# A change to a kernel

A Trainium2 kernel in raw Bass. Each change is traced through the code before it is run; then its result is given, and at the end why.

## The inputs

The reference program's inputs, by name, type and shape:

~~~text
x: float32 [16, 56, 128]
ctx_1024: float32 [16, 1500, 128]
mask_BxSxS2_ik1: int32 [16, 56, 1500]
g_xattn: float32 [2]
g_ffn: float32 [2]
L0_xattn_Wq: float32 [128, 128]
L0_xattn_bq: float32 [128]
L0_xattn_Wk: float32 [128, 128]
L0_xattn_bk: float32 [128]
L0_xattn_Wv: float32 [128, 128]
L0_xattn_bv: float32 [128]
L0_xattn_Wo: float32 [128, 128]
L0_xattn_bo: float32 [128]
L0_ffn_gate_w: float32 [128, 8]
L0_ffn_w1: float32 [8, 128, 512]
L0_ffn_b1: float32 [8, 512]
L0_ffn_w2: float32 [8, 512, 128]
L0_ffn_b2: float32 [8, 128]
L1_xattn_wq_kernel: float32 [128, 128]
L1_xattn_wq_bias: float32 [128]
L1_xattn_wk_kernel: float32 [128, 128]
L1_xattn_wk_bias: float32 [128]
L1_xattn_wv_kernel: float32 [128, 128]
L1_xattn_wv_bias: float32 [128]
L1_xattn_wo_kernel: float32 [128, 128]
L1_xattn_wo_bias: float32 [128]
L1_ffn_gate_W: float32 [128, 8]
L1_ffn_W1: float32 [8, 128, 64]
L1_ffn_b1: float32 [8, 64]
L1_ffn_W2: float32 [8, 64, 128]
L1_ffn_b2: float32 [8, 128]
L1_ffn_Ws1: float32 [128, 64]
L1_ffn_bs1: float32 [64]
L1_ffn_Ws2: float32 [64, 128]
L1_ffn_bs2: float32 [128]
L1_ffn_route_scale: float32 []
~~~

## The kernel

This version passes the check below. Parts that the changes do not touch are left out, as marked.

~~~python
from contextlib import ExitStack
import concourse.bass as bass
from concourse import mybir
ALU = mybir.AluOpType
ACT = mybir.ActivationFunctionType
AX = mybir.AxisListType
F32 = mybir.dt.float32
F16 = mybir.dt.float16
I32 = mybir.dt.int32
LAYERS = 2
B, S, D, S2 = 16, 56, 128, 1500
H = 16
HD = D // H
PAIRS = H // 2
PR = 2 * HD
G = B // 2
T = 2 * S
NB = LAYERS * B
KT, KP = 12, 125
CH, CW = 3, 500
KPC = CW // KP
MASK0 = 3 * PR
SHIFT0 = MASK0 + S
ROWS = SHIFT0 + 2
RING = 4
NMAX = CH * PAIRS
MAXES_PER_KT = NMAX // KT
E_LAG = 3
AV_LAG = E_LAG + 2
QK_SCALE = 4.0
EXP_SCALE = 1.0 / (QK_SCALE * QK_SCALE * float(HD) ** 0.5)
BIG = 32768.0
EPS = 1e-5
E0, F0C = 8, 4
E1, F1 = 8, 64
NE = 8
COLS = {}
# ... lines 38 to 41 left out
    COLS[_name] = (_at, _at + _n)
    _at += _n
NCOLS = _at
BO, GX, GF, RS, NBC = 0, 2 * D, 2 * D + 2, 2 * D + 4, 2 * D + 5
def has_k(s):
    return -1 <= s <= NB - 2
def has_v(s):
    return 0 <= s <= NB - 1
def has_m(s):
    return 0 <= s <= NB - 1
def has_q(s):
    return s % 2 == 1 and -1 <= s <= NB - 3
def has_a(s):
    return s % 2 == 1 and 3 <= s <= NB + 1
def has_f(s):
    return s % 2 == 0 and 4 <= s <= NB + 2
def has_end(s):
    return s % 2 == 1 and 5 <= s <= NB + 3
def is_batch(n):
    return 0 <= n < NB
def layer_of(n):
    return n // B
def tile_at(kt, lag):
    return (1, kt - lag) if kt >= lag else (2, kt - lag + KT)
def kv_uses(s):
    uses = []
    if has_k(s):
        uses += [(2, "k0", 1), (4, "k1", 1), (6, "k2", 1)]
    if has_v(s):
        uses += [(8, "v0", 1), (9, "v1", 1), (10, "v2", 1)]
    return uses
def fh_uses(s):
    uses = []
    if has_q(s):
        uses += [(6, "qT", 2), (7, "q", 1)]
    if has_a(s):
        uses += [(10, "h0", 1), (11, "h1", 1)]
    if has_f(s) and layer_of(s - 3) == 0:
        uses += [(e - 2, f"h{e}", 1) for e in range(2, 8)]
    return uses
def fy_uses(s):
    uses = []
    if has_m(s - 1):
# ... lines 85 to 87 left out
    if is_batch(s - 2):
        uses.append((5, "sum", 1))
    if has_a(s):
        uses += [(7, "y", 1), (9, "xT", 1), (10, "lg", 1)]
    if has_f(s):
        uses += [(2, "gT", 1)] + [(8 + i, f"y{i}", 1) for i in range(4)]
    return sorted(uses, key=lambda u: u[0])
def issued_before(uses, s, kt):
    if kt > 0:
        return [(0, u[1]) for u in uses(s) if u[0] == kt - 1]
    return [(1, u[1]) for u in uses(s - 1) if u[0] == KT - 1]
def experts_of(i):
    e = 4 * (i // 2) + i % 2
    return e, e + 2
def before(uses, s, freed=False):
    return sum(u[2] if freed else 1 for t in range(-1, s) for u in uses(t))
def upto(uses, s, name, freed=False):
    n = before(uses, s, freed)
    for u in uses(s):
        n += u[2] if freed else 1
        if u[1] == name:
            return n
    raise KeyError((s, name))
def links(s):
    n = 0
    if has_m(s - 1):
        n += 2
    if has_q(s):
        n += 2
    if is_batch(s - 2):
# ... lines 118 to 124 left out
    return n
def b_total(n):
    return 48 * min(n + 1, B) + 64 * max(0, n + 1 - B)
class Step:
    def __init__(self, s0, turn=None, turns=1):
        self.s, self.turn, self.turns = s0, turn, turns
    def at(self, f):
        v = f(self.s)
        if self.turn is None:
            return v
        d = f(self.s + 2) - v
        assert all(f(self.s + 2 * i) == v + i * d for i in range(self.turns))
        return v + self.turn * d if d else v
PEELED_AND_LOOPS = [-1, 0, 1, 2, 3, 4, (5, 5), 15, 16, 17, 18, 19, 20, (21, 4), 29, 30, 31, 32, 33, 34, 35]
def run_steps(eng, step):
    for item in PEELED_AND_LOOPS:
        if isinstance(item, tuple):
            s0, turns = item
            with eng.Fori(0, turns) as turn:
                step(Step(s0, turn, turns))
                step(Step(s0 + 1, turn, turns))
        else:
            step(Step(item))
def build(nc, x, ctxT, mask, wpack, bqrow, bcast, wo, bvc, w1_0, w2_0, b2_0, w1_1, w2_1, b2_1, ws2, bs1, out):
    with ExitStack() as ctx:
        def sb(name, shape, dt=F32):
            return ctx.enter_context(nc.sbuf_tensor(name, shape, dt))
        def ps(name, shape):
            return ctx.enter_context(nc.psum_tensor(name, shape, F32))
        def sem(name):
            return ctx.enter_context(nc.semaphore(name))
        W = sb("W", [128, NCOLS])
        def w(name):
            a, b = COLS[name]
            return W[:, a:b]
# ... lines 160 to 172 left out
        ident = sb("ident", [128, 128])
        ident16 = sb("ident16", [128, 128], F16)
        sel = sb("sel", [128, 128])
        rowmask = sb("rowmask", [128, 4])
        headmask = sb("headmask", [128, 2, 2, S])
        bvm = sb("bvm", [128, LAYERS, 2, 2, S])
        ones = sb("ones", [128, T])
        before_me = sb("before_me", [T, NE, NE])
        mhalf = sb("mhalf", [T, 1])
        pick = sb("pick", [S, H, S], F16)
        X = sb("X", [T, G * D])
        C = sb("C", [128, 2, S2])
        khi = sb("khi", [128, S2], F16)
        klo = sb("klo", [128, S2], F16)
        kop = sb("kop", [128, 2, PAIRS, S2], F16)
        qmax = sb("qmax", [128, 2, PAIRS, 2, S], F16)
        qexp = sb("qexp", [128, 2, PAIRS, 2, S], F16)
        V = sb("V", [128, 2, KT, PAIRS, 32])
        P = sb("P", [128, RING, PAIRS * T])
        maskin = sb("maskin", [T, S2], I32)
        maskop = sb("maskop", [T, S2], F16)
        shift_rows = maskin[0:1, :].bitcast(F16).rearrange("a (i n) -> a i n", i=2)
        masksink = sb("masksink", [T, S2], F16)
        masksum = sb("masksum", [T, 1])
        keep = sb("keep", [T, 1])
        stq, mvq = sb("stq", [T, 6]), sb("mvq", [T, 2])
        stf, mvf = sb("stf", [T, 6]), sb("mvf", [T, 2])
        veq, rsq, rkq = sb("veq", [T, 1]), sb("rsq", [T, 1]), sb("rkq", [T, 1])
        vef, rsf = sb("vef", [T, 1]), sb("rsf", [T, 1])
        xnq = sb("xnq", [T, D])
        xnqT = sb("xnqT", [128, T])
        keepT = sb("keepT", [1, T])
        qhi = sb("qhi", [128, T], F16)
        qlo = sb("qlo", [128, T], F16)
        mx = sb("mx", [T, 2, CH, PAIRS])
        m8 = sb("m8", [T, PAIRS])
        cc = sb("cc", [T, 2, PAIRS], F16)
        ct = sb("ct", [2 * PAIRS, T], F16)
        OM = sb("OM", [128, 2, 2 * T])
        rden = sb("rden", [128, 2 * T])
        ON0 = sb("ON0", [128, 2 * T])
        ON = sb("ON", [128, 2, 2, 2, S])
# ... lines 215 to 227 left out
        HR = sb("HR", [128, E0 * F0C, T])
# ... lines 229 to 236 left out
        c_in = [sem("c_in0"), sem("c_in1")]
        mask_in = sem("mask_in")
        init_p = sem("init_p")
        init_v = sem("init_v")
# ... lines 241 to 243 left out
        init_dma = sem("init_dma")
        kop_in = [sem(f"kop_in{c}") for c in range(CH)]
        qmax_in = sem("qmax_in")
        qexp_in = [sem("qexp_in0"), sem("qexp_in1")]
        shift_in = sem("shift_in")
        mask_done, masksum_done, keep_done = sem("mask_done"), sem("masksum_done"), sem("keep_done")
        khi_done = sem("khi_done")
        kv_ready, kv_free = sem("kv_ready"), sem("kv_free")
# ... lines 252 to 254 left out
        av_done, o_free = sem("av_done"), sem("o_free")
        fh_ready, fh_free = sem("fh_ready"), sem("fh_free")
        fy_ready, fy_free = sem("fy_ready"), sem("fy_free")
        statq_done, rstdq_done, xnq_done = sem("statq_done"), sem("rstdq_done"), sem("xnq_done")
        statf_done, rstdf_done, xnf_done = sem("statf_done"), sem("rstdf_done"), sem("xnf_done")
        on_done = sem("on_done")
        logit_done, gexp_done, gate_done = sem("logit_done"), sem("gexp_done"), sem("gate_done")
        gelu_done = sem("gelu_done")
        x_done = sem("x_done")
        dve_link, pool_link = sem("dve_link"), sem("pool_link")
        stored = sem("stored")
        passed = sem("passed")
        block = ctx.enter_context(nc.Block())
        def apart(eng):
            eng.sem_inc(passed, 1)
        def groups(f):
            return lambda s: sum(f(t) for t in range(-1, s))
        q_count, a_count, f_count = groups(has_q), groups(has_a), groups(has_f)
        def mask_count(s):
            return sum(has_q(t) and t + 1 >= B for t in range(-1, s))
        @block.sync
        def _(sp):
            sp.dma_start(W[:, :], wpack).then_inc(w_in, 16)
            sp.dma_start(C[:, 0, :], ctxT[0]).then_inc(c_in[0], 16)
            sp.dma_start(X[:, :].rearrange("t (g d) -> t g d", g=G),
                         x.rearrange("(g t) d -> t g d", g=G)).then_inc(x_in, 16)
            sp.dma_start(bq_row[:, :], bqrow).then_inc(w_in, 16)
            sp.dma_start(bc[:, :], bcast.partition_broadcast(128)).then_inc(w_in, 16)
            sp.wait_ge(init_v, 1)
            sp.wait_ge(init_p, 5)
            for b in range(2):
                sp.dma_start(kop[MASK0:SHIFT0, b, :, :],
                             maskop[0:S, :].unsqueeze(1).broadcast_to([S, PAIRS, S2])).then_inc(init_dma, 16)
                for i in range(2):
                    sp.dma_start(kop[SHIFT0 + i:SHIFT0 + i + 1, b, :, :],
                                 shift_rows[:, i:i + 1, :].broadcast_to([1, PAIRS, S2])).then_inc(init_dma, 16)
                sp.dma_start(qmax[MASK0:SHIFT0, b, :, :, :],
                             pick[:, :, :].rearrange("s (p j) q -> s p j q", j=2)).then_inc(init_dma, 16)
            def late_loads():
# ... lines 294 to 301 left out
                sp.dma_start(w2a[:, :, :, :], w2_0.rearrange("e (c f) d -> f e c d", c=F0C)).then_inc(f_in, 16)
                sp.dma_start(w1b[:, :, :], w1_1.rearrange("e d f -> d e f")).then_inc(f_in, 16)
                sp.dma_start(w2b[:, :, :], w2_1.rearrange("(c e) f d -> (e f) c d", e=2)).then_inc(f_in, 16)
                sp.dma_start(b2x[0:NE, 0, :], b2_0).then_inc(f_in, 16)
                sp.dma_start(b2x[:, 1, :], b2_1).then_inc(f_in, 16)
                sp.dma_start(ws2b[:, :], ws2).then_inc(f_in, 16)
                sp.dma_start(bs1b[:, :], bs1).then_inc(f_in, 16)
                sp.wait_ge(init_dma, 128)
                sp.dma_start(maskin[:, :], mask[0]).then_inc(mask_in, 16)
            def key_chunk(st, ahead, c):
                n, cols = st.s + ahead, slice(c * CW, (c + 1) * CW)
                dst = n % 2
                sp.wait_ge(kv_free, st.at(lambda s: upto(kv_uses, s + ahead - 1, f"k{c}", True)))
                apart(sp)
                if n >= 2:
                    sp.wait_ge(st_ready, st.at(lambda s: 2 * (KT * (s + ahead - 2) + KPC * (c + 1))))
                    apart(sp)
                if n >= B and c == 0 and n % 2 == 0:
                    sp.wait_ge(mask_done, st.at(lambda s: mask_count(s) + 1))
                    apart(sp)
                for row, part in ((0, khi), (PR, klo), (2 * PR, khi)):
                    sp.dma_start(kop[row:row + PR, dst, :, cols], part[:, cols]).then_inc(kop_in[c], 16)
                if n >= B:
                    half = S * (n % 2)
                    sp.dma_start(kop[MASK0:SHIFT0, dst, :, cols],
                                 maskop[half:half + S, cols].unsqueeze(1).broadcast_to([S, PAIRS, CW])
                                 ).then_inc(kop_in[c], 16)
            def step(st):
                s = st.s
                if has_m(s - 1):
                    sp.wait_ge(fy_free, st.at(lambda s: upto(fy_uses, s, "ct", True)))
                    apart(sp)
                    sp.dma_start(qexp[SHIFT0:ROWS, (s - 1) % 2, :, :, :].rearrange("r p j q -> r (p j q)"),
                                 ct[:, :]).then_inc(shift_in, 16)
                if has_k(s - 1):
                    key_chunk(st, 0, 2)
                if has_m(s):
                    if s == 0:
                        sp.wait_ge(init_dma, 128)
                    sp.wait_ge(qmax_in, st.at(lambda s: 96 * (s + 1)))
                    apart(sp)
                    if is_batch(s - 2):
                        sp.wait_ge(st_ready, st.at(lambda s: 2 * KT * (s - 1)))
                        apart(sp)
                    sp.dma_start(qexp[0:SHIFT0, s % 2, :, :, :], qmax[0:SHIFT0, s % 2, :, :, :]).then_inc(qexp_in[s % 2], 16)
                if s == 0:
                    late_loads()
                if has_k(s):
                    key_chunk(st, 1, 0)
                    if has_q(s):
                        sp.wait_ge(fh_free, st.at(lambda s: upto(fh_uses, s, "q", True)))
                        apart(sp)
                    if s >= 1:
                        sp.wait_ge(mx_ready, st.at(lambda s: NMAX * s))
                        apart(sp)
                        sp.wait_ge(qexp_in[(s - 1) % 2], st.at(lambda s: 16 * ((s - 1) // 2 + 1)))
                        apart(sp)
                    half = S * ((s + 1) % 2)
                    for row, part in ((0, qhi), (PR, qhi), (2 * PR, qlo)):
                        for j in range(2):
                            sp.dma_start(qmax[row + HD * j:row + HD * (j + 1), (s + 1) % 2, :, j, :],
                                         part[64 * j:64 * (j + 1), half:half + S]).then_inc(qmax_in, 16)
                if s % 2 == 0 and B <= s <= NB - 4:
                    group = st.at(lambda s: (s + 2 - B) // 2)
                    sp.wait_ge(mask_done, st.at(mask_count))
                    apart(sp)
                    src = mask[group] if isinstance(group, int) else mask[bass.ds(group, 1)].rearrange("a t k -> (a t) k")
                    sp.dma_start(maskin[:, :], src).then_inc(mask_in, 16)
                if has_k(s):
                    key_chunk(st, 1, 1)
                if 0 <= s <= NB - 3:
                    sp.wait_ge(kv_ready, st.at(lambda s: upto(kv_uses, s, "v2")))
                    apart(sp)
                    if st.turn is None:
                        src = ctxT[(s + 2) % B]
                    else:
                        src = ctxT[bass.ds(st.at(lambda s: s + 2 - (B if st.s >= B else 0)) & (B - 1), 1)].rearrange("a d k -> (a d) k")
                    sp.dma_start(C[:, s % 2, :], src).then_inc(c_in[s % 2], 16)
            run_steps(sp, step)
            sp.wait_ge(x_done, 2 * G)
            sp.dma_start(out.rearrange("(g t) d -> t g d", g=G),
                         X[:, :].rearrange("t (g d) -> t g d", g=G)).then_inc(stored, 16)
            sp.wait_ge(stored, 16)
        @block.gpsimd
        def _(pool):
            nc.gpsimd.memset(shift_rows[:, 0, :], -BIG).then_inc(init_p, 1)
            nc.gpsimd.memset(shift_rows[:, 1, :], -1.0).then_inc(init_p, 1)
            nc.gpsimd.memset(maskop[:, :], 0.0).then_inc(init_p, 1)
            nc.gpsimd.memset(pick[:, :, :], 0.0).then_inc(init_p, 1)
            pool.wait_ge(init_p, 4)
            nc.gpsimd.affine_select(out=pick[:, :, :], in_=pick[:, :, :], compare_op=ALU.not_equal, fill=BIG,
                                    base=0, pattern=[[0, H], [-1, S]], channel_multiplier=1).then_inc(init_p, 1)
            nc.gpsimd.memset(ident[:, :], 0.0).then_inc(init_p, 1)
            nc.gpsimd.memset(ident16[:, :], 0.0).then_inc(init_p, 1)
            nc.gpsimd.memset(sel[:, :], 0.0).then_inc(init_p, 1)
            nc.gpsimd.memset(before_me[:, :, :], 1.0).then_inc(init_p, 1)
            nc.gpsimd.memset(mhalf[:, :], -0.5).then_inc(init_p, 1)
            nc.gpsimd.memset(keep[:, :], 1.0).then_inc(init_p, 1)
            pool.wait_ge(init_p, 11)
            for m in (ident, ident16):
                nc.gpsimd.affine_select(out=m[:, :], in_=m[:, :], compare_op=ALU.not_equal, fill=1.0,
                                        base=0, pattern=[[-1, 128]], channel_multiplier=1).then_inc(init_p, 1)
            nc.gpsimd.affine_select(out=sel[:, :].rearrange("p (g i) -> p g i", g=4),
                                    in_=sel[:, :].rearrange("p (g i) -> p g i", g=4),
                                    compare_op=ALU.not_equal, fill=1.0, base=-PR,
                                    pattern=[[-32, 4], [0, 32]], channel_multiplier=1).then_inc(init_p, 1)
            nc.gpsimd.affine_select(out=before_me[:, :, :], in_=before_me[:, :, :], compare_op=ALU.is_gt, fill=0.0,
                                    base=0, pattern=[[1, NE], [-1, NE]], channel_multiplier=0).then_inc(init_p, 1)
            linked = [0]
            def link(ins):
                linked[0] += 1
                ins.then_inc(pool_link, 1)
            def pool_links(s):
                return sum(2 * has_q(t) + has_a(t) for t in range(-1, s))
            def step(st):
                s = st.s
                if has_q(s) and s + 1 >= B:
                    pool.wait_ge(mask_in, st.at(lambda s: 16 * (mask_count(s) + 1)))
                    apart(pool)
                    for c in range(CH):
                        pool.wait_ge(kop_in[c], st.at(b_total))
                        apart(pool)
                    if s + 1 > B:
                        pool.wait_ge(masksum_done, st.at(mask_count))
                        apart(pool)
                    nc.gpsimd.tensor_scalar(maskop[:, :], maskin[:, :], 0, -BIG, ALU.is_equal, ALU.mult
                                            ).then_inc(mask_done, 1)
                if has_q(s):
                    pool.wait_ge(statq_done, st.at(lambda s: q_count(s) + 1))
                    apart(pool)
                    nc.gpsimd.tensor_scalar(veq[:, :], mvq[:, 1:2], EPS, None, ALU.add).then_inc(pool_link, 1)
                    pool.wait_ge(pool_link, st.at(lambda s: pool_links(s) + 1))
                    nc.gpsimd.tensor_tensor(rsq[:, :], veq[:, :], mhalf[:, :], ALU.pow).then_inc(pool_link, 1)
                    pool.wait_ge(pool_link, st.at(lambda s: pool_links(s) + 2))
                    if s + 1 >= B:
                        pool.wait_ge(keep_done, st.at(lambda s: mask_count(s) + 1))
                    nc.gpsimd.tensor_tensor(rkq[:, :], rsq[:, :], keep[:, :], ALU.mult).then_inc(rstdq_done, 1)
                if has_a(s):
                    n = 2 * has_q(s) + 1
                    pool.wait_ge(statf_done, st.at(lambda s: a_count(s) + 1))
                    apart(pool)
                    nc.gpsimd.tensor_scalar(vef[:, :], mvf[:, 1:2], EPS, None, ALU.add).then_inc(pool_link, 1)
                    pool.wait_ge(pool_link, st.at(lambda s: pool_links(s) + n))
                    nc.gpsimd.tensor_tensor(rsf[:, :], vef[:, :], mhalf[:, :], ALU.pow).then_inc(rstdf_done, 1)
            run_steps(pool, step)
        @block.scalar
        def _(act):
            act.wait_ge(w_in, 48)
            nc.scalar.activation(gains[:, :], bc[:, GX:GX + 4], ACT.Tanh).then_inc(init_a, 1)
            act.wait_ge(init_v, 7)
            def exps(st, kt):
                back, tile = tile_at(kt, E_LAG)
                if not is_batch(st.s - back):
                    return
                slot = tile % RING
                for h in range(2):
                    act.wait_ge(st_ready, st.at(lambda s: 2 * (KT * (s - back) + tile) + h + 1))
                    if h == 0 and (st.s > back or tile >= RING):
                        act.wait_ge(av_done, st.at(lambda s: KT * (s - back) + tile - RING + 1))
                    nc.scalar.activation(P[0:KP, slot, h * 4 * T:(h + 1) * 4 * T], pST[0:KP, h, 0:4 * T], ACT.Exp,
                                         scale=EXP_SCALE).then_inc(exp_done, 1)
            def step(st):
                s = st.s
                for kt in range(KT):
                    exps(st, kt)
                    for use in [u[1] for u in kv_uses(s) if u[0] == kt]:
                        c = int(use[1])
                        act.wait_ge(kv_ready, st.at(lambda s: upto(kv_uses, s, use)))
                        if use[0] == "k":
                            if s >= 0:
                                act.wait_ge(kop_in[c], st.at(b_total))
                            nc.scalar.activation(khi[:, c * CW:(c + 1) * CW], pKV[:, 0:CW], ACT.Identity,
                                                 bias=w(f"bk{layer_of(s + 1)}"), scale=1.0).then_inc(khi_done, 1)
                        else:
                            if s >= 2:
                                act.wait_ge(av_done, st.at(lambda s: KT * (s - 1)))
                            nc.scalar.activation(
                                V[0:KP, s % 2, 4 * c:4 * c + 4, :, 0:PR].rearrange("k t p i -> k (t p) i"),
                                pKV[0:KP, :].rearrange("k (m i) -> k m i", i=PR), ACT.Copy).then_inc(kv_free, 1)
                    if kt == 4 and has_q(s) and s + 1 >= B:
                        act.wait_ge(mask_done, st.at(lambda s: mask_count(s) + 1))
                        nc.scalar.activation(masksink[:, :], maskop[:, :], ACT.Copy, accum_out=masksum[:, :]
                                             ).then_inc(masksum_done, 1)
                    if kt == 11 and has_a(s):
                        act.wait_ge(logit_done, st.at(lambda s: a_count(s) + 1))
                        if layer_of(s - 2) == 0:
                            nc.scalar.activation(ge[:, :], lg[:, :], ACT.Exp, bias=lneg[:, :], scale=1.0,
                                                 accum_out=gse[:, :]).then_inc(gexp_done, 1)
                        else:
                            nc.scalar.activation(ge[:, :], lg[:, :], ACT.Exp, scale=-1.0).then_inc(gexp_done, 1)
                    if kt == 7 and has_f(s):
                        act.wait_ge(fh_free, st.at(lambda s: before(fh_uses, s + 1, True)))
                        if layer_of(s - 3) == 0:
                            nc.scalar.activation(HR[:, :, :], HR[:, :, :], ACT.Gelu).then_inc(gelu_done, 2)
                        else:
                            nc.scalar.activation(HR[:, 0:4, :], HR[:, 0:4, :], ACT.Gelu).then_inc(gelu_done, 1)
                            nc.scalar.activation(HR[0:F1, 4, :], HR[0:F1, 4, :], ACT.Gelu).then_inc(gelu_done, 1)
            run_steps(act, step)
        @block.vector
        def _(dve):
            nc.vector.memset(qmax[:, :, :, :, :].rearrange("p b r j q -> p (b r j q)"), 0.0).then_inc(init_v, 1)
            dve.wait_ge(w_in, 48)
            for l in range(LAYERS):
                a = COLS[f"wq{l}"][0]
                nc.vector.tensor_scalar(W[:, a:a + 2 * D], W[:, a:a + 2 * D], QK_SCALE, None, ALU.mult).then_inc(init_v, 1)
            a = COLS["bk0"][0]
            nc.vector.tensor_scalar(W[:, a:a + 2], W[:, a:a + 2], QK_SCALE, None, ALU.mult).then_inc(init_v, 1)
            nc.vector.tensor_scalar(bq_row[:, :], bq_row[:, :], QK_SCALE, None, ALU.mult).then_inc(init_v, 1)
            Vf = V[:, :, :, :, :].rearrange("k b t p i -> k (b t p) i")
            nc.vector.memset(Vf[:, :, PR:PR + 1], 1.0).then_inc(init_v, 1)
# ... lines 512 to 517 left out
            def late_constants():
# ... lines 519 to 526 left out
                for j in range(2):
                    for l in range(LAYERS):
                        for r in range(2):
                            nc.vector.tensor_scalar(bvm[:, l, r, j, :], ones[:, 0:S], rowmask[:, j:j + 1],
                                                    bvE[:, l, r:r + 1], ALU.mult, ALU.mult).then_inc(init_l, 1)
                    nc.vector.tensor_scalar(headmask[:, :, j, :], ones[:, :].rearrange("p (r q) -> p r q", r=2),
                                            rowmask[:, j:j + 1], rowmask[:, 2:3], ALU.mult, ALU.add).then_inc(init_l, 1)
                for l in range(LAYERS):
                    nc.vector.tensor_scalar(tbo[:, l, :], bc[0:T, BO + l * D:BO + (l + 1) * D], gains[0:T, l:l + 1], None,
                                            ALU.mult).then_inc(init_l, 1)
                dve.wait_ge(init_l, 17)
                dve.wait_ge(f_in, 16 * 8)
            def links_before(s):
                return sum(links(t) for t in range(-1, s))
            def step(st):
                s = st.s
                linked = [0]
                def link(ins, alone=False):
                    linked[0] += 1
                    k = linked[0]
                    ins.then_inc(dve_link, 1)
                    dve.wait_ge(dve_link, st.at(lambda s: links_before(s) + k))
                    if alone:
                        apart(dve)
                def xg(f):
                    v = st.at(lambda s: D * (f(s) % G))
                    return X[:, bass.ds(v, D)] if st.turn is not None else X[:, v:v + D]
                def ready(sem_, uses, back, name):
                    dve.wait_ge(sem_, st.at(lambda s: upto(uses, s - back, name)))
                def freed(sem_, uses, back, name):
                    dve.wait_ge(sem_, st.at(lambda s: upto(uses, s - back, name, True)))
                def low_parts(back, use):
                    c, n = int(use[1]), s - back + 1
                    dve.wait_ge(khi_done, st.at(lambda s: CH * (s - back + 1) + c + 1))
                    nc.vector.scalar_tensor_tensor(
                        out=klo[:, c * CW:(c + 1) * CW], in0=pKV[:, 0:CW], scalar=w(f"bk{layer_of(n)}"),
                        in1=khi[:, c * CW:(c + 1) * CW], op0=ALU.add, op1=ALU.subtract).then_inc(kv_free, 1)
                def hidden(back, use):
# ... lines 565 to 575 left out
                    else:
                        nc.vector.tensor_scalar(HR[0:F1, 4, :], pFH[0:F1, 0:T], bs1b[:, 0:1], None, ALU.add
                                                ).then_inc(fh_free, 1)
                def from_fh(back, use):
                    if use == "qT":
                        ready(fh_ready, fh_uses, back, use)
                        nc.vector.tensor_copy(xnqT[:, :], pFH[:, 0:T]).then_inc(fh_free, 1)
                        nc.vector.tensor_copy(keepT[:, :], pFH[0:1, 128:128 + T]).then_inc(fh_free, 1)
                    elif use == "q":
                        ready(fh_ready, fh_uses, back, use)
                        if s > 0:
                            dve.wait_ge(qmax_in, st.at(lambda s: 96 * (s + 1)))
                        link(nc.vector.tensor_copy(qhi[:, :], pFH[:, 0:T]))
                        nc.vector.tensor_tensor(qlo[:, :], pFH[:, 0:T], qhi[:, :], ALU.subtract).then_inc(fh_free, 1)
                    else:
                        hidden(back, use)
                def from_fy(back, use):
                    ready(fy_ready, fy_uses, back, use)
                    l = layer_of(s - back - 2)
                    if use == "ct":
                        if s > 1:
                            dve.wait_ge(shift_in, st.at(lambda s: 16 * (s - 1)))
                        nc.vector.tensor_copy(ct[:, :], pFY[0:2 * PAIRS, 0:T // 2].bitcast(F16)).then_inc(fy_free, 1)
                    elif use == "sum":
                        nc.vector.reciprocal(rden[:, :], pFY[:, 0:2 * T]).then_inc(fy_free, 1)
                        freed(fy_free, fy_uses, back, use)
                        link(nc.vector.tensor_tensor(ON0[:, :], OM[:, s % 2, :], rden[:, :], ALU.mult))
                        nc.vector.tensor_tensor(ON[:, :, :, s % 2, :].rearrange("p r j q -> p (r j) q"),
                                                ON0[:, :].rearrange("p (n q) -> p n q", q=S),
                                                bvm[:, l, :, :, :].rearrange("p r j q -> p (r j) q"),
                                                ALU.add).then_inc(on_done, 1)
                    elif use == "y":
                        nc.vector.scalar_tensor_tensor(out=XF0[:, :], in0=pFY[0:T, 0:D], scalar=gains[0:T, l:l + 1],
                                                       in1=xg(lambda s: (s - 3) // 2), op0=ALU.mult, op1=ALU.add
                                                       ).then_inc(fy_free, 1)
                        freed(fy_free, fy_uses, back, use)
                        link(nc.vector.tensor_tensor(XF[:, :], XF0[:, :], tbo[:, l, :], ALU.add))
                        link(nc.vector.bn_stats(stf[:, :], XF[:, :]), alone=True)
                        nc.vector.bn_aggr(mvf[:, :], stf[:, :]).then_inc(statf_done, 1)
                    elif use == "xT":
                        nc.vector.tensor_copy(xnfT[:, :], pFY[:, 0:T]).then_inc(fy_free, 1)
                    elif use == "lg":
                        nc.vector.tensor_copy(lg[:, :], pFY[0:T, 0:NE]).then_inc(fy_free, 1)
                        freed(fy_free, fy_uses, back, use)
                        if l == 0:
                            link(nc.vector.tensor_reduce(lmax[:, :], lg[:, :], AX.X, ALU.max))
                        nc.vector.tensor_scalar(lneg[:, :], lmax[:, :] if l == 0 else lg[:, 0:1], -1.0, None,
                                                ALU.mult).then_inc(logit_done, 1)
                    elif use == "gT":
                        nc.vector.tensor_copy(gateT[:, :], pFY[0:NE + 1, 0:T]).then_inc(fy_free, 1)
                    elif use == "yb":
                        l = layer_of(s - 4)
                        nc.vector.tensor_tensor(acc[:, 0, :], pFY[0:T, 0:D], acc[:, 1, :], ALU.add).then_inc(fy_free, 1)
                        freed(fy_free, fy_uses, back, use)
                        nc.vector.scalar_tensor_tensor(out=xg(lambda s: (s - 5) // 2), in0=acc[:, 0, :],
                                                       scalar=gains[0:T, 2 + l:3 + l], in1=XF[:, :],
                                                       op0=ALU.mult, op1=ALU.add).then_inc(x_done, 1)
                    else:
                        for j, e in enumerate(experts_of(int(use[1]))):
                            y = pFY[0:T, j * D:(j + 1) * D]
                            if e == 0:
                                ins = nc.vector.tensor_scalar(acc[:, 0, :], y, gate[:, 0:1], None, ALU.mult)
                            else:
                                ins = nc.vector.scalar_tensor_tensor(out=acc[:, j, :], in0=y, scalar=gate[:, e:e + 1],
                                                                     in1=acc[:, 1 - j, :], op0=ALU.mult, op1=ALU.add)
                            if j:
                                ins.then_inc(fy_free, 1)
                                freed(fy_free, fy_uses, back, use)
                            else:
                                link(ins)
                def shares():
                    dve.wait_ge(gexp_done, st.at(lambda s: a_count(s)))
                    if layer_of(s - 3) == 0:
                        link(nc.vector.reciprocal(g1[:, 0:1], gse[:, :]))
                        link(nc.vector.tensor_scalar(gp[:, :], ge[:, :], g1[:, 0:1], None, ALU.mult))
                    else:
                        link(nc.vector.tensor_scalar(g1[:, :], ge[:, :], 1.0, None, ALU.add))
                        link(nc.vector.reciprocal(g2[:, :], g1[:, :]))
                        link(nc.vector.tensor_scalar(gp[:, :], g2[:, :], bc[0:T, RS:RS + 1], None, ALU.mult))
                    pj = gp[:, :].unsqueeze(1).broadcast_to([T, NE, NE])
                    pe_ = gp[:, :].unsqueeze(2).broadcast_to([T, NE, NE])
                    nc.vector.tensor_tensor(ggt[:, :, :], pj, pe_, ALU.is_gt)
                    link(nc.vector.tensor_tensor(geq[:, :, :], pj, pe_, ALU.is_equal))
                    link(nc.vector.tensor_tensor(gel[:, :, :], geq[:, :, :], before_me[:, :, :], ALU.mult))
                    link(nc.vector.tensor_tensor(grk[:, :, :], gel[:, :, :], ggt[:, :, :], ALU.add))
                    link(nc.vector.tensor_reduce(rank[:, :], grk[:, :, :], AX.X, ALU.add))
                    link(nc.vector.scalar_tensor_tensor(out=gsp[:, :], in0=rank[:, :], scalar=1.5, in1=gp[:, :],
                                                        op0=ALU.is_lt, op1=ALU.mult))
                    link(nc.vector.tensor_reduce(gden[:, :], gsp[:, :], AX.X, ALU.add))
                    link(nc.vector.reciprocal(grd[:, :], gden[:, :]))
                    nc.vector.tensor_scalar(gate[:, 0:NE], gsp[:, :], grd[:, :], None, ALU.mult).then_inc(gate_done, 1)
                if s == 1:
                    late_constants()
                for kt in range(KT):
                    if kt == 0 and has_m(s - 1):
                        dve.wait_ge(max_done, st.at(lambda s: NMAX * s))
                        link(nc.vector.tensor_reduce(m8[:, :], mx[:, (s - 1) % 2, :, :].rearrange("t c p -> t p c"), AX.X, ALU.max))
                        if s > 1:
                            dve.wait_ge(fy_ready, st.at(lambda s: upto(fy_uses, s - 1, "ct")))
                        link(nc.vector.tensor_scalar(cc[:, 0, :], m8[:, :], 1.0 / BIG, None, ALU.mult))
                        nc.vector.scalar_tensor_tensor(out=cc[:, 1, :], in0=cc[:, 0, :], scalar=-BIG, in1=m8[:, :],
                                                       op0=ALU.mult, op1=ALU.add).then_inc(cc_ready, 1)
                    if kt == AV_LAG and is_batch(s - 2):
                        dve.wait_ge(av_done, st.at(lambda s: KT * (s - 1)))
                        nc.vector.tensor_tensor(OM[:, s % 2, :], pO[:, 0:2 * T],
                                                headmask[:, :, :, :].rearrange("p r j q -> p (r j q)"),
                                                ALU.mult).then_inc(o_free, 1)
                    if has_m(s):
                        m = MAXES_PER_KT * kt
                        dve.wait_ge(mx_ready, st.at(lambda s: NMAX * s + m + 1))
                        nc.vector.tensor_reduce(mx[:, s % 2, m // PAIRS, m % PAIRS:m % PAIRS + 1],
                                                pMX[0:T, 0, 0:CW], AX.X, ALU.max).then_inc(max_done, 1)
                    if has_a(s) and kt == 9:
                        dve.wait_ge(rstdf_done, st.at(lambda s: a_count(s) + 1))
                        nc.vector.tensor_scalar(xnf[:, :], XF[:, :], mvf[:, 0:1], rsf[:, :],
                                                ALU.subtract, ALU.mult).then_inc(xnf_done, 1)
                    for back, use in issued_before(kv_uses, s, kt):
                        if use[0] == "k":
                            low_parts(back, use)
                    for back, use in issued_before(fy_uses, s, kt):
                        from_fy(back, use)
                    for back, use in issued_before(fh_uses, s, kt):
                        from_fh(back, use)
                    if has_m(s):
                        m = MAXES_PER_KT * kt + 1
                        dve.wait_ge(mx_ready, st.at(lambda s: NMAX * s + m + 1))
                        nc.vector.tensor_reduce(mx[:, s % 2, m // PAIRS, m % PAIRS:m % PAIRS + 1],
                                                pMX[0:T, 1, 0:CW], AX.X, ALU.max).then_inc(max_done, 1)
                    if has_f(s) and kt == 0:
                        shares()
                    if has_q(s) and kt == 1:
                        if s + 1 >= B:
                            dve.wait_ge(x_done, st.at(lambda s: (s + 1 - B) // 2 + 1))
                        link(nc.vector.bn_stats(stq[:, :], xg(lambda s: (s + 1) // 2)), alone=True)
                        nc.vector.bn_aggr(mvq[:, :], stq[:, :]).then_inc(statq_done, 1)
                    if has_q(s) and s + 1 >= B and kt == 5:
                        dve.wait_ge(masksum_done, st.at(lambda s: mask_count(s) + 1))
                        nc.vector.tensor_scalar(keep[:, :], masksum[:, :], -BIG * (S2 - 0.5), None, ALU.is_gt
                                                ).then_inc(keep_done, 1)
                    if has_q(s) and kt == 6:
                        dve.wait_ge(rstdq_done, st.at(lambda s: q_count(s) + 1))
                        nc.vector.tensor_scalar(xnq[:, :], xg(lambda s: (s + 1) // 2), mvq[:, 0:1], rkq[:, :],
                                                ALU.subtract, ALU.mult).then_inc(xnq_done, 1)
                assert linked[0] == links(s), (s, linked[0], links(s))
            run_steps(dve, step)
        @block.tensor
        def _(pe):
            pe.wait_ge(init_v, 5)
            pe.wait_ge(init_p, 15)
            def score_half(st, kt, h):
# ... lines 726 to 728 left out
                b = (st.s - back) % 2
                if tile == 0 and h == 0:
                    pe.wait_ge(qexp_in[b], st.at(lambda s: 16 * ((s - back) // 2 + 1)))
                    pe.wait_ge(shift_in, st.at(lambda s: 16 * (s - back + 1)))
                if st.s > back or tile > 0:
                    pe.wait_ge(exp_done, st.at(lambda s: 2 * (KT * (s - back) + tile) + h - 1))
                for i in range(4):
# ... lines 736 to 741 left out
            def weigh(st, kt):
# ... lines 743 to 750 left out
                for r in range(2):
                    pe.wait_ge(exp_done, st.at(lambda s: 2 * (KT * (s - back) + tile) + r + 1))
                    for g in range(4):
                        p = 4 * r + g
                        mm = nc.tensor.matmul(pO[32 * g:32 * (g + 1), r * T:(r + 1) * T],
                                              V[0:KP, b, tile, p, :], P[0:KP, tile % RING, p * T:(p + 1) * T],
                                              start=(tile == 0 and r == 0), stop=(tile == KT - 1), skip_group_check=True)
                mm.then_inc(av_done, 1)
            def max_scores(st, m):
# ... lines 760 to 764 left out
                if p == 0:
                    pe.wait_ge(kop_in[c], st.at(b_total))
                if st.s > 0 or m > 1:
                    pe.wait_ge(max_done, st.at(lambda s: NMAX * s + m - 1))
                nc.tensor.matmul(pMX[0:T, m % 2, 0:CW],
# ... lines 770 to 777 left out
                def free(sem_, uses, name):
                    first = before(uses, s) == 0 and uses(s)[0][1] == name
                    if not first:
                        def n(s):
                            u = [x for x in uses(s) if x[1] == name][0]
                            return upto(uses, s, name, True) - u[2]
                        pe.wait_ge(sem_, st.at(n))
# ... lines 785 to 881 left out
def kernel(**inputs):
# ... lines 883 to 885 left out
    def arr(name):
        return np.asarray(inputs[name])
    def pairs_last(a):
        return a.reshape(a.shape[:-1] + (PAIRS, PR)).swapaxes(-1, -2).reshape(a.shape)
# ... lines 890 to 916 left out
    for name, a in arrays.items():
        a = np.ascontiguousarray(a)
        given[f"in_{name}"] = a
        args.append(nc.dram_tensor(f"in_{name}", a.shape, mybir.dt.from_np(a.dtype), kind="ExternalInput").ap())
    args.append(nc.dram_tensor("out_0", (B * S, D), F32, kind="ExternalOutput").ap())
# ... lines 922 to 925 left out
~~~

## The check

Each version is built for the chip and then run in the instruction-level simulator with its race detector on. The run must end, and the outputs must be finite and agree with the reference within bounds. A version can fail by a data race, a semaphore race, a deadlock, NaN or inf, wrong values, a read of memory that it has not written, or a refusal by the build. The simulator fills memory that was never written with NaN and refuses most reads of bytes that still belong to an earlier tile. The race detector takes semaphore waits and drains, with what follows from them, as order. Queue order serves between TensorE's matmuls and transposes, except in the row-tile case below; on another engine it does not order a compute instruction's write after an earlier compute instruction's read, whatever the distance. It also counts as data races, when nothing orders them, two engines on one PSUM bank and 32-partition quadrant, reads included; two matmuls from different row tiles of one tiling mode into one bank and quadrant; and two Pool instructions in which different Q7 cores both read or both write the same 16 partitions, the cores being counted from each operand's start partition. A wait on an engine's compute instruction covers its earlier compute instructions. Most reads of SBUF or PSUM bytes last written under another tensor's name are refused, padding included.

## Change 1, to the kernel above

~~~diff
--- before.py
+++ after.py
@@ -57,6 +57,8 @@
     return s % 2 == 0 and 4 <= s <= NB + 2
 def has_end(s):
     return s % 2 == 1 and 5 <= s <= NB + 3
+def has_mask(s):
+    return s % 2 == 0 and B - 2 <= s <= NB - 4
 def is_batch(n):
     return 0 <= n < NB
 def layer_of(n):
@@ -192,7 +194,7 @@
         maskin = sb("maskin", [T, S2], I32)
         maskop = sb("maskop", [T, S2], F16)
         shift_rows = maskin[0:1, :].bitcast(F16).rearrange("a (i n) -> a i n", i=2)
-        masksink = sb("masksink", [T, S2], F16)
+        maskraw = sb("maskraw", [T, S2], F16)
         masksum = sb("masksum", [T, 1])
         keep = sb("keep", [T, 1])
         stq, mvq = sb("stq", [T, 6]), sb("mvq", [T, 2])
@@ -270,8 +272,8 @@
         def groups(f):
             return lambda s: sum(f(t) for t in range(-1, s))
         q_count, a_count, f_count = groups(has_q), groups(has_a), groups(has_f)
-        def mask_count(s):
-            return sum(has_q(t) and t + 1 >= B for t in range(-1, s))
+        mask_count = groups(lambda t: has_q(t) and t + 1 >= B)
+        maskraw_count = groups(has_mask)
         @block.sync
         def _(sp):
             sp.dma_start(W[:, :], wpack).then_inc(w_in, 16)
@@ -317,7 +319,7 @@
                     sp.wait_ge(st_ready, st.at(lambda s: 2 * (KT * (s + ahead - 2) + KPC * (c + 1))))
                     apart(sp)
                 if n >= B and c == 0 and n % 2 == 0:
-                    sp.wait_ge(mask_done, st.at(lambda s: mask_count(s) + 1))
+                    sp.wait_ge(masksum_done, st.at(lambda s: (s + ahead - B) // 2 + 1))
                     apart(sp)
                 for row, part in ((0, khi), (PR, klo), (2 * PR, khi)):
                     sp.dma_start(kop[row:row + PR, dst, :, cols], part[:, cols]).then_inc(kop_in[c], 16)
@@ -361,9 +363,9 @@
                         for j in range(2):
                             sp.dma_start(qmax[row + HD * j:row + HD * (j + 1), (s + 1) % 2, :, j, :],
                                          part[64 * j:64 * (j + 1), half:half + S]).then_inc(qmax_in, 16)
-                if s % 2 == 0 and B <= s <= NB - 4:
-                    group = st.at(lambda s: (s + 2 - B) // 2)
-                    sp.wait_ge(mask_done, st.at(mask_count))
+                if s % 2 and has_mask(s + 1) and s >= B:
+                    group = st.at(lambda s: (s + 3 - B) // 2)
+                    sp.wait_ge(mask_done, st.at(maskraw_count))
                     apart(sp)
                     src = mask[group] if isinstance(group, int) else mask[bass.ds(group, 1)].rearrange("a t k -> (a t) k")
                     sp.dma_start(maskin[:, :], src).then_inc(mask_in, 16)
@@ -415,16 +417,13 @@
                 return sum(2 * has_q(t) + has_a(t) for t in range(-1, s))
             def step(st):
                 s = st.s
-                if has_q(s) and s + 1 >= B:
-                    pool.wait_ge(mask_in, st.at(lambda s: 16 * (mask_count(s) + 1)))
+                if has_mask(s):
+                    pool.wait_ge(mask_in, st.at(lambda s: 16 * (maskraw_count(s) + 1)))
                     apart(pool)
-                    for c in range(CH):
-                        pool.wait_ge(kop_in[c], st.at(b_total))
+                    if s >= B:
+                        pool.wait_ge(masksum_done, st.at(maskraw_count))
                         apart(pool)
-                    if s + 1 > B:
-                        pool.wait_ge(masksum_done, st.at(mask_count))
-                        apart(pool)
-                    nc.gpsimd.tensor_scalar(maskop[:, :], maskin[:, :], 0, -BIG, ALU.is_equal, ALU.mult
+                    nc.gpsimd.tensor_scalar(maskraw[:, :], maskin[:, :], 0, -BIG, ALU.is_equal, ALU.mult
                                             ).then_inc(mask_done, 1)
                 if has_q(s):
                     pool.wait_ge(statq_done, st.at(lambda s: q_count(s) + 1))
@@ -480,7 +479,9 @@
                                 pKV[0:KP, :].rearrange("k (m i) -> k m i", i=PR), ACT.Copy).then_inc(kv_free, 1)
                     if kt == 4 and has_q(s) and s + 1 >= B:
                         act.wait_ge(mask_done, st.at(lambda s: mask_count(s) + 1))
-                        nc.scalar.activation(masksink[:, :], maskop[:, :], ACT.Copy, accum_out=masksum[:, :]
+                        for c in range(CH):
+                            act.wait_ge(kop_in[c], st.at(b_total))
+                        nc.scalar.activation(maskop[:, :], maskraw[:, :], ACT.Copy, accum_out=masksum[:, :]
                                              ).then_inc(masksum_done, 1)
                     if kt == 11 and has_a(s):
                         act.wait_ge(logit_done, st.at(lambda s: a_count(s) + 1))
@@ -675,6 +676,10 @@
                         link(nc.vector.tensor_scalar(cc[:, 0, :], m8[:, :], 1.0 / BIG, None, ALU.mult))
                         nc.vector.scalar_tensor_tensor(out=cc[:, 1, :], in0=cc[:, 0, :], scalar=-BIG, in1=m8[:, :],
                                                        op0=ALU.mult, op1=ALU.add).then_inc(cc_ready, 1)
+                    for back, use in issued_before(fy_uses, s, kt):
+                        from_fy(back, use)
+                    for back, use in issued_before(fh_uses, s, kt):
+                        from_fh(back, use)
                     if kt == AV_LAG and is_batch(s - 2):
                         dve.wait_ge(av_done, st.at(lambda s: KT * (s - 1)))
                         nc.vector.tensor_tensor(OM[:, s % 2, :], pO[:, 0:2 * T],
@@ -692,10 +697,6 @@
                     for back, use in issued_before(kv_uses, s, kt):
                         if use[0] == "k":
                             low_parts(back, use)
-                    for back, use in issued_before(fy_uses, s, kt):
-                        from_fy(back, use)
-                    for back, use in issued_before(fh_uses, s, kt):
-                        from_fh(back, use)
                     if has_m(s):
                         m = MAXES_PER_KT * kt + 1
                         dve.wait_ge(mx_ready, st.at(lambda s: NMAX * s + m + 1))
~~~

### Trace

1. Hunks in order.
- `has_mask(s)` is new: even s with 14 <= s <= 28.
- `masksink` is renamed `maskraw`, same shape [T, S2] F16.
- `mask_count` is rebuilt with `groups`; `maskraw_count` counts `has_mask`.
- SP `key_chunk`: the wait on `mask_done` becomes a wait on `masksum_done`.
- SP mask load: moves from even s to odd s, with a new group index and a new `mask_done` count.
- Pool: the mask conversion moves from odd steps to `has_mask` steps, writes `maskraw`, and loses its `kop_in` waits.
- ACT at kt 4: gains three `kop_in` waits, reads `maskraw`, writes `maskop` and `masksum`.
- DVE: the `from_fy` and `from_fh` loops move ahead of the `OM` product, the even max reduction, `xnf` and `low_parts`.

2. `mask_count`: the old sum over t in range(-1, s) of `has_q(t) and t + 1 >= B` equals the new `groups(...)`. `has_q` gives a bool in both. Values: 0 at s=15, 1 at 16 and 17, 2 at 18. No change.

3. Steps with `has_mask`: 14, 16, 18, 20, 22, 24, 26, 28, eight of them. Consumer steps on ACT, `kt == 4 and has_q(s) and s + 1 >= B`: 15, 17, ..., 29, also eight. The pairing 14→15, 16→17 is consistent on paper.

4. Is each producer step emitted? `PEELED_AND_LOOPS` holds `(5, 5)`. `run_steps` emits `step(Step(5, turn, 5))` and `step(Step(6, turn, 5))` once, inside `Fori(0, 5)`. Turns run s = 5,6 / 7,8 / 9,10 / 11,12 / 13,14. So s=14 is the second half of the last turn.
In Pool's `step`, `s = st.s`, which is 6 for that body. `if has_mask(s)` is a Python test: 6 is even, but 14 <= 6 is false. No conversion is emitted in the loop body, so the turn standing for s=14 performs none. The old condition first held at s=15, which is a peeled item; the new first step falls inside a loop.

5. The other Pool steps: 16, 18 and 20 are peeled and emit it. In `(21, 4)`, Step(22) has `has_mask(22)` true and covers 22, 24, 26, 28. Thus seven conversions exist against eight consumers, and the missing one is the first.

6. ACT at s=15, kt 4: `act.wait_ge(mask_done, mask_count(15) + 1)` = 1. The only increment of `mask_done` in the changed code is Pool's conversion. Before Pool reaches s=16 it has issued none. Can Pool reach s=16 independently? At s=15 Pool has `has_q(15)` true (15 <= 29), and since s + 1 = 16 >= B it runs `pool.wait_ge(keep_done, mask_count(15) + 1)` = 1. `keep_done` comes from DVE at s=15, kt 5, after `dve.wait_ge(masksum_done, 1)`. `masksum_done` comes from the ACT activation behind the `mask_done` wait. The cycle is ACT(mask_done) ← Pool step 16 ← keep_done ← DVE ← masksum_done ← ACT.

7. Could an unseen increment break the cycle? The partly left-out functions include `late_loads` and `late_constants`, which run at s=0 and s=1. The old code counted `mask_done` from 0, with one increment per odd masked step, and its waits (`mask_count(s) + 1`) relied on that. A hidden increment would have made the old waits too weak. The printed lines show none.

8. Suppose Pool did reach s=16. It waits `mask_in` for 16 * (`maskraw_count(16)` + 1) = 32. The first 16 come from `late_loads` (`mask[0]`). The next load on SP is `if s % 2 and has_mask(s + 1) and s >= B`. At s=15, `has_mask(16)` is true but 15 >= 16 is false: no load. At s=17: group = (17 + 3 - 16)//2 = 2, behind `mask_done` >= `maskraw_count(17)` = 2. So group 1 is never loaded, and SP would wait for two conversions while Pool waits for the second load. That is a second cycle, independent of the one in step 6. Old code at s=16: group 1, `mask_done` >= 1, which was satisfiable.

9. SP at s=15: `key_chunk(st, 1, 0)` has n=16, c=0, even, and waits `masksum_done` >= (15 + 1 - 16)//2 + 1 = 1. It is stuck behind the same ACT activation. In the loop, Step(21) gives 4, then 5, 6, 7: linear, so `at` does not assert. `maskraw_count` at 22, 24, 26, 28 is 4, 5, 6, 7, linear too; the group at 21 to 27 is 4 to 7. The build has no reason to refuse here.

10. Operand legality: Pool writes `maskraw` F16 from I32 in SBUF, as it did to `maskop`. ACT copies SBUF to SBUF with an F32 accumulator. The renamed tensor has no size growth. `maskraw` has no writer before ACT's first read, but that read sits behind the `mask_done` wait and never executes.

11. `maskop` reuse: the memset and the initial `kop` DMAs are covered by `init_dma` 128 on SP. ACT's first write would come after `kop_in[c]` >= `b_total(15)` = 48 * 16 = 768, and it is not reached either.

12. DVE move, could something fail before s=15?
- `sum` is issued at kt 5 and taken at kt 6; `OM` is written at kt 5, so it still precedes the read, and the `sum` path has its `freed` wait before reading.
- `y` is taken at kt 8 and `xnf` is at kt 9 behind `rstdf_done`; `xT` is taken at kt 10. The order between them is kept.
- `gT` and `y0` to `y3` are taken after `shares()` at kt 0; the previous `y3` is taken at kt 0 of an odd step, where `shares()` is absent.
- `link` values follow emission order and the number per step is unchanged, so the final `assert` holds.
- `kv_free`: `k2` is freed by `low_parts` at kt 7 at the latest, before `v0` at kt 8, so the mix with ACT is unchanged.

13. The move also puts `fy_ready` and `fh_ready` waits before the even reduction m = 2*kt. Does PE issue the kt-1 product only after a score needing `max_done` at 2*kt+1? The order inside PE's `step` is left out, so this stays open. If it did bite, it would also be a hang.

14. Weighing. The certain fault is that the first mask conversion, due at s=14, lies in the `(5, 5)` loop, where `has_mask(6)` is false. Every schedule then stops at s=15 with ACT waiting for `mask_done` 1, DVE for `masksum_done`, Pool for `keep_done` and SP for `masksum_done`. The skipped load of group 1 would stop it again. No earlier race was found on the printed lines. The forecast is a deadlock.

Verdict before the run: it deadlocks (chance of passing: 2 in 100).

### Result

The version deadlocked.

~~~text
DeadlockException: Deadlock detected!
simulate(): machine quiescent with 40 timeline(s) still parked — deadlock:
  core 0 I-1147: parked on SemWait { wait: SyncWait { sync_type: semaphore, id: 122, ant_name: Some("keep_done"), wait_mode: sem_ge_imm, wait_value: Some(1), wait_reg: None }, receive_overhead_ns: 35 }
  core 0 I-1966: parked on SemWait { wait: SyncWait { sync_type: semaphore, id: 120, ant_name: Some("mask_done"), wait_mode: sem_ge_imm, wait_value: Some(1), wait_reg: None }, receive_overhead_ns: 4 }
  core 0 I-4151: parked on SemWait { wait: SyncWait { sync_type: semaphore, id: 121, ant_name: Some("masksum_done"), wait_mode: sem_ge_imm, wait_value: Some(1), wait_reg: None }, receive_overhead_ns: 7 }
[cut]
~~~

## Trying a fix

Steps 4 and 6 found this: the conversion due at 14 is never emitted, so `mask_done` 1 (I-1966), `masksum_done` 1 (I-4151) and `keep_done` 1 (I-1147) park. Step 8 found the guard that skips group 1. The message is cut. Both need mending; peeled step 4 can convert group 0.

~~~diff
--- before.py
+++ after.py
@@ -59,5 +59,5 @@
     return s % 2 == 1 and 5 <= s <= NB + 3
 def has_mask(s):
-    return s % 2 == 0 and B - 2 <= s <= NB - 4
+    return s == 4 or (s % 2 == 0 and B <= s <= NB - 4)
 def is_batch(n):
     return 0 <= n < NB
@@ -364,5 +364,5 @@
                             sp.dma_start(qmax[row + HD * j:row + HD * (j + 1), (s + 1) % 2, :, j, :],
                                          part[64 * j:64 * (j + 1), half:half + S]).then_inc(qmax_in, 16)
-                if s % 2 and has_mask(s + 1) and s >= B:
+                if s % 2 and has_mask(s + 1) and s >= B - 1:
                     group = st.at(lambda s: (s + 3 - B) // 2)
                     sp.wait_ge(mask_done, st.at(maskraw_count))
~~~

Step 4 converts group 0 after `mask_in` 16, giving ACT at 15 its `mask_done` 1. SP loads group 1 at 15, so `mask_in` reaches 32 for Pool at 16; counts stay 4 to 7 in the last loop. `masksum_done` and `kop_in` guard reuse of `maskraw` and `maskop`. The remaining risk is the moved DVE blocks against left-out PE lines, or a race in steps that never ran. It weighs less than the closed cycle. Chance of passing: 84 in 100.

The patched version passed the check.

The run confirms that the two hunks together remove the hang and that the moved DVE blocks and the steps never reached before hold; the patched version was not run on a chip. No run tested either hunk alone. The patch cures the fault. It gives up only the conversion's place at step 14, one step ahead of its use. Splitting 13 and 14 off the loop `(5, 5)` would be another place, untried.

## Why change 1 failed

The rule comes from the code: a Python guard on `st.s` decides once for all turns of a rolled body, so a producer whose first step is a later turn is not emitted, and a wait whose increment sits behind itself never ends. Before the change, the first conversion stood in the peeled step 15, beside its consumer.

SP does not reach its `masksum_done` wait at s=15. `key_chunk` waits first for `st_ready` 344, which needs tile 3 of batch 14, whose scores wait for exps that ACT issues only after its parked wait.

The second fault is a guard that skips a load whose data a later conversion waits for. `s >= B - 1` loads `mask[1]` at s=15, behind `mask_done` >= `maskraw_count(15)` = 1. A chip would hang too, since the Trainium skill's page "Debugging Trainium Hangs" lists unsatisfiable semaphore waits as a cause (not run).

The trace in hindsight. The forecast of a deadlock was right. Step 4 decided it, by setting the Python test against `st.s` = 6, and step 6 closed the cycle.

Step 14 is false in one detail, that SP stops waiting for `masksum_done`: `key_chunk` waits for `st_ready` first, at 2 * (12 * 14 + 4) = 344. ACT has issued only 340 exps when it parks, while the scores of tile 3 need 341 and 342. Step 9 passes over that earlier wait. The cycle of step 6 does not need SP.

Step 7 rested on left-out lines for its claim of no hidden increment; the parked `mask_done` wait at 1 settles that. Step 13 left open PE's order in the left-out part of `step`; the patched version keeps the moved DVE loops, so in the simulator they do not hang. The second fault, in step 8, is mended in the patched version.

To carry over. When a guarded producer moves to another step of a partly rolled schedule, check whether the new first step is peeled or a later turn of a loop whose guard is tested only on the first turn's value. Then count the emitted increments and loads against every wait.
